# A change to a kernel

A Trainium2 kernel in raw Bass. Each change is traced through the code before it is run; then its result is given, and at the end why.

## The inputs

From the reference program:

~~~python
kernel_name = 'mk_adaln_ffn_d1_seqx_r8_5de5d0'
~~~

The reference program's inputs, by name, type and shape:

~~~text
x: float32 [32, 32, 256]
cond_2048: float32 [32, 256]
L0_cond_ada_w: float32 [256, 1536]
L0_cond_ada_b: float32 [1536]
L0_cond_qkv_w: float32 [256, 6144]
L0_cond_qkv_b: float32 [6144]
L0_cond_out_w: float32 [2048, 256]
L0_cond_out_b: float32 [256]
L0_cond_ffn_w1: float32 [256, 1024]
L0_cond_ffn_b1: float32 [1024]
L0_cond_ffn_w2: float32 [1024, 256]
L0_cond_ffn_b2: float32 [256]
L0_ffn_w1: float32 [1024, 256]
L0_ffn_g1: float32 [256]
L0_ffn_w2: float32 [1024, 256]
L0_ffn_g2: float32 [256]
L0_ffn_w3: float32 [256, 1024]
L0_ffn_g3: float32 [1024]
~~~

## The kernel

This version passes the check below. Parts that the changes do not touch are left out, as marked.

~~~python
from contextlib import ExitStack
import concourse.bass as bass
from concourse import mybir
F32 = mybir.dt.float32
F32R = mybir.dt.float32r
BF16 = mybir.dt.bfloat16
ALU = mybir.AluOpType
ACT = mybir.ActivationFunctionType
AX = mybir.AxisListType
P = 128
LN_EPS = 1e-6
RMS_EPS = 1e-8
# ... lines 13 to 24 left out
def adaln_bitffn(nc, x, cond, ada_w, ada_b, qkv_w, qkv_b, out_w, out_b, ffn_w1, ffn_b1, ffn_w2, ffn_b2,
                 w1, g1, w2, g2, w3, g3, out):
    NB, TB, D = x.shape
# ... lines 28 to 32 left out
    H = INNER // DH
    HG = 4
    NG = H // HG
    GC = HG * DH
    MLP = ffn_w1.shape[1]
    MT = MLP // P
# ... lines 39 to 60 left out
    with ExitStack() as ctx:
# ... lines 62 to 69 left out
        NBIAS = 6 * KD + 3 * H + MT
# ... lines 71 to 89 left out
        f2_hi = sb("f2_hi", [P, MT, D], F32R)
        f2_lo = sb("f2_lo", [P, MT, D], F32R)
# ... lines 92 to 110 left out
        w3t = sb("w3t", [P, MT, D], BF16)
# ... lines 112 to 122 left out
        h_hi = sb("h_hi", [P, MT, QT], F32R)
        h_lo = sb("h_lo", [P, MT, QT], F32R)
# ... lines 125 to 143 left out
        hf = work[:, 0:MT * QT].rearrange("p (m t) -> p m t", m=MT)
# ... lines 145 to 154 left out
        hqt_bf = bf_work[:, 2 * D:4 * D].bitcast(BF16).rearrange("p (m t) -> p m t", m=MT)
        hsq_dump = work[:, TW + MLP:TW + MLP + 2 * D].bitcast(BF16)
        late_h = w_stage[:, 0:2 * MLP].rearrange("p (i c) -> p i c", i=2)
        late_xa = w_stage[:, 2 * MLP:2 * MLP + 2 * D].rearrange("p (i d) -> p i d", i=2)
        late_dump = w_stage[:, 2 * MLP + 2 * D:2 * MLP + 4 * D].bitcast(BF16)
        late_rows = wo_stage[:, :, :].rearrange("p h d -> p (h d)")
        late_hq = late_rows[:, 0:2 * D].bitcast(BF16)
        late_hqt = late_rows[:, 2 * D:4 * D].bitcast(BF16).rearrange("p (m t) -> p m t", m=MT)
# ... lines 163 to 181 left out
        late_z_banks = ((wide_bank, proj_bank), (wide_bank, proj_bank))
# ... lines 183 to 297 left out
        def _(sp):
# ... lines 299 to 307 left out
            def load_next_qk(u, hg):
                for c in range(HALVES):
                    sp.wait_ge(qk_hi, HALVES * u + c + 1)
                    sp.wait_ge(qk_lo, HALVES * u + c + 1)
                    load_qk((hg + 1) % NG, c)
            def load_next_v(u, hg):
                sp.wait_ge(vw_hi, u + 1)
                sp.wait_ge(vw_lo, u + 1)
                load_v((hg + 1) % NG)
            def load_wo(hg):
                sp.dma_start(wo_stage[:, :, :], wo_d[:, hg * HG:(hg + 1) * HG, :]).then_inc(wo_in, 16)
            def load_next_wo(u, hg):
                sp.wait_ge(wo_hi_made, u + 1)
                sp.wait_ge(wo_lo_made, u + 1)
                load_wo((hg + 1) % NG)
# ... lines 323 to 370 left out
            sp.dma_start(f2_stage.rearrange("p (m c) -> p m c", m=MT), ffn2_d).then_inc(f2_in, 16)
# ... lines 372 to 383 left out
            with sp.Fori(0, NQ - 2) as g:
                Q = g + 1
                for hg in range(NG):
                    load_next_qk(NG * Q + hg, hg)
                    if hg == 1:
                        next_gate1(Q)
                    load_next_v(NG * Q + hg, hg)
                    load_next_wo(NG * Q + hg - 1, (hg - 1) % NG)
# ... lines 392 to 395 left out
            for hg in range(NG):
                if hg < NG - 1:
                    load_next_qk(NG * Q + hg, hg)
                if hg == 1:
                    next_gate1(Q)
                if hg < NG - 1:
                    load_next_v(NG * Q + hg, hg)
                load_next_wo(NG * Q + hg - 1, (hg - 1) % NG)
# ... lines 404 to 409 left out
        def _(pe):
# ... lines 411 to 418 left out
            def qk_unit(u, h, first=False):
# ... lines 420 to 425 left out
                elif not first:
# ... lines 427 to 463 left out
            def out_proj(u, t, hg):
# ... lines 465 to 469 left out
                three_pass(out_bank[:, t * D:(t + 1) * D],
                           [(at_hi[:, t, h, :], at_lo[:, t, h, :], wo_hi[:, h, :], wo_lo[:, h, :])
                            for h in range(HG)], start=(hg == 0 and t == 0),
                           stop=(hg == NG - 1 and t == 1)).then_inc(out_mm, 1)
# ... lines 474 to 512 left out
            def tern_turn(p):
# ... lines 514 to 518 left out
                for b in range(2):
                    dst = (wide_bank[0], turn_bank)[b][:, :].bitcast(BF16)
                    for m in range(MT):
# ... lines 522 to 527 left out
            for hg in range(NG):
# ... lines 529 to 553 left out
                elif hg == 1:
                    tern_totals()
                elif hg == 3:
# ... lines 557 to 564 left out
            def ffn1(b, banks=wide_bank):
                pe.wait_ge(f1_lo_made, KD)
                pe.wait_ge(x2_hi_made, b + 1)
                pe.wait_ge(x2_lo_made, b + 1)
                for m in range(MT):
                    pair = m // 2
                    if m % 2 == 0 and pair >= 2:
                        pe.wait_ge(gelu_done, MT * b + 2 * (pair - 1))
                    cols = slice(m * P, (m + 1) * P)
                    mm = three_pass(banks[pair % 2][:, (m % 2) * QT:(m % 2 + 1) * QT],
                                    [(f1_hi[:, k, cols], f1_lo[:, k, cols], x2_hi[:, k, :], x2_lo[:, k, :])
                                     for k in range(KD)])
                    if m % 2 == 1:
                        mm.then_inc(ffn1_mm, 1)
            def ffn2(b, t):
                pe.wait_ge(h_hi_made, (MT // 2) * (b + 1))
                pe.wait_ge(h_lo_made, (MT // 2) * (b + 1))
                pe.wait_ge(f2_lo_made, 2)
                pe.wait_ge(x2_scaled, b + 1)
                tok = slice(t * P, (t + 1) * P)
                three_pass(ffn2_bank[t][:, 0:D],
                           [(h_hi[:, m, tok], h_lo[:, m, tok], f2_hi[:, m, :], f2_lo[:, m, :])
                            for m in range(MT)]).then_inc(ffn2_mm, 1)
            def end_ffn2(b):
                last = MT // 2 - 1
                for j in range(MT // 2):
                    pe.wait_ge(h_hi_made, (MT // 2) * b + j + 1)
                    pe.wait_ge(h_lo_made, (MT // 2) * b + j + 1)
# ... lines 593 to 600 left out
            def q_turn(b, t):
                pe.wait_ge(q_ready, 2 * b + t + 1)
                pe.wait_ge(ffn2_read, 2 * b + 2)
                if t == 1:
                    pe.wait_ge(q_kept, 2 * b + 1)
                dst = turn_bank[:, t * D:(t + 1) * D].bitcast(BF16)
                for i in range(2):
                    for k in range(KD):
                        mm = pe.transpose(dst[:, (i * KD + k) * P:(i * KD + k + 1) * P],
                                          q_bf[:, t, i, k * P:(k + 1) * P], ident_bf[:, :])
                mm.then_inc(q_turned, 1)
            def z_product(b, t, c, banks=wide_bank, read=None):
                if c == 0:
                    pe.wait_ge(q_kept, 2 * b + t + 1)
                if read is not None:
                    pe.wait_ge(h_ready, 4 * b + read)
                for i in range(2):
                    for k in range(KD):
                        mm = pe.matmul(banks[i][:, :], qt_bf[:, t, i * KD + k, :], w12t[:, i, k, c * MC:(c + 1) * MC],
                                       start=(k == 0), stop=(k == KD - 1))
                mm.then_inc(z_mm, 1)
            def hq_turn(b, t, dst=turn_bank, rows=hq_bf):
# ... lines 623 to 627 left out
                for m in range(MT):
# ... lines 629 to 631 left out
            def last_product(b, t, dst, rows=hqt_bf):
                pe.wait_ge(hq_kept, 2 * b + t + 1)
                for m in range(MT):
                    mm = pe.matmul(dst[:, 0:D], rows[:, m, :], w3t[:, m, :], start=(m == 0), stop=(m == MT - 1))
                mm.then_inc(last_mm, 1)
            with pe.Fori(0, NQ - 2) as g:
                u = NG * (g + 1)
                x1_wait(g + 1)
                for h in range(HG):
                    qk_unit(u, h)
                v_unit(u, 0)
                for t in range(2):
                    attend(u - 1, t)
                v_unit(u, 1)
                for t in range(2):
                    out_proj(u - 1, t, NG - 1)
                for t in range(2):
                    score(u, t)
                for h in range(HG - 1):
                    qk_unit(u + 1, h)
                x2_turn(g)
                qk_unit(u + 1, HG - 1)
                v_unit(u + 1, 0)
                for t in range(2):
                    attend(u, t)
                v_unit(u + 1, 1)
                ffn1(g)
                pe.wait_ge(out_read, 2 * (g + 1))
                for t in range(2):
                    out_proj(u, t, 0)
                for t in range(2):
                    score(u + 1, t)
                for t in range(2):
                    ffn2(g, t)
                for h in range(HG):
                    qk_unit(u + 2, h)
                v_unit(u + 2, 0)
                for t in range(2):
                    attend(u + 1, t)
                v_unit(u + 2, 1)
                q_turn(g, 0)
                z_product(g, 0, 0)
                out_proj(u + 1, 0, 1)
                z_product(g, 0, 1, read=1)
                out_proj(u + 1, 1, 1)
                q_turn(g, 1)
                z_product(g, 1, 0, read=2)
                for t in range(2):
                    score(u + 2, t)
                z_product(g, 1, 1, read=3)
                for h in range(HG):
                    qk_unit(u + 3, h)
                for t in range(2):
                    v_unit(u + 3, t)
                hq_turn(g, 0)
                for t in range(2):
                    attend(u + 2, t)
                pe.wait_ge(h_ready, 4 * g + 4)
                last_product(g, 0, wide_bank[0])
                for t in range(2):
                    out_proj(u + 2, t, 2)
                hq_turn(g, 1)
                for t in range(2):
                    score(u + 3, t)
                last_product(g, 1, wide_bank[1])
            a, b = NQ - 2, NQ - 1
            for hg in range(NG):
                u = NG * b + hg
                if hg == 0:
                    x1_wait(b)
                for h in range(HG):
                    qk_unit(u, h)
                    if hg == 1 and h == HG - 2:
                        x2_turn(a)
                v_unit(u, 0)
                for t in range(2):
# ... lines 708 to 732 stand in the diff
                pe.wait_ge(h_ready, 4 * a + 3)
                last_product(a, t, wide_bank[t], late_hqt)
            pe.wait_ge(hq_kept, 2 * b)
            for t in range(2):
                q_turn(b, t)
                for c in range(2):
                    if t + c == 0:
                        pe.wait_ge(h_ready, 4 * b)
                    elif t == 1 and c == 0:
                        pe.wait_ge(out_ready, 2 * b)
                    z_product(b, t, c, end_z_banks[t][c], read=1 if t + c == 2 else None)
            for t in range(2):
                hq_turn(b, t, end_hq_bank[t])
                last_product(b, t, end_last_bank[t])
        @block.vector
        def _(dve):
            own = Count(startup_steps)
            def after(n):
                dve.wait_ge(startup_steps, n)
            dve.wait_ge(ident_made, 2)
            dve.tensor_copy(ident_bf[:, :], ident[:, :]).then_inc(ident_bf_made, 1)
            def x_stats(i):
                dve.wait_ge(x_in[i], 16)
                for t in (2 * i, 2 * i + 1):
                    n = own.up(dve.bn_stats(bn[:, t, :], xin[:, t, :]))
                for t in (2 * i, 2 * i + 1):
                    after(n)
                    n = own.up(dve.bn_aggr(mv[:, t, :], bn[:, t, :]))
                after(n)
                dve.tensor_scalar(var_eps[:, 2 * i:2 * i + 2], mv[:, 2 * i:2 * i + 2, 1], LN_EPS, None,
                                  ALU.add).then_inc(var_ready, 1)
            def x_norm(i):
                dve.wait_ge(rstd_ready, i + 1)
                if i >= 2:
                    dve.wait_ge(x_turned, i - 1)
                for t in (2 * i, 2 * i + 1):
                    dve.tensor_scalar(xn[:, t % 4, :], xin[:, t, :], mv[:, t, 0:1], rstd[:, t:t + 1], ALU.subtract,
                                      ALU.mult).then_inc(xn_ready, 1)
            def x1_scale(i):
                def cols(j):
                    return ada_t[:, j:j + KD, i * QB:(i + 1) * QB].unsqueeze(3).broadcast_to([P, KD, QB, TB])
                dve.wait_ge(x_turned, i + 1)
                place = (i - 1) % NQ
                d4 = x1[:, :, place * QT:(place + 1) * QT].rearrange("p k (b t) -> p k b t", b=QB)
                s4 = (turn_bank, wide_bank[0])[i % 2][:, :].rearrange("p (k b t) -> p k b t", k=KD, b=QB)
                n = own.up(dve.tensor_tensor(d4, s4, cols(KD), ALU.mult))
                after(n)
                dve.tensor_tensor(d4, d4, cols(0), ALU.add).then_inc(x1_ready, 1)
            def x1_split(Q, place):
                src = x1[:, :, bass.ds(place * QT, QT)]
                dve.tensor_copy(x1_hi[:, :, :], src).then_inc(x1_hi_made, 1)
                dve.wait_ge(x1_hi_made, Q + 1)
                dve.tensor_tensor(x1_lo[:, :, :], src, x1_hi[:, :, :].bitcast(F32), ALU.subtract).then_inc(x1_lo_made, 1)
            def ada_columns(i, src):
                dve.wait_ge(ada_mm, i + 1)
                dst = ada_t[:, 2 * KD * i:2 * KD * (i + 1), :]
                first = 3 * KD * i
                n = own.up(dve.tensor_tensor(
                    dst, src[:, 0:2 * KD * NB].rearrange("p (j b) -> p j b", j=2 * KD),
                    bias_cols[:, first:first + 2 * KD].unsqueeze(2).broadcast_to([P, 2 * KD, NB]), ALU.add))
                after(n)
                dve.tensor_scalar(dst[:, KD:, :], dst[:, KD:, :], 1.0, None, ALU.add).then_inc(ada_made, 1)
            def split_qk(u, c, first=False):
                s = slice(c * CH, (c + 1) * CH)
                dve.wait_ge(qkw_in[c], 32 * (u + 1))
                if not first:
                    dve.wait_ge(projected, NPROJ * (u - 1) + 2 * (c + 1))
                dve.tensor_copy(w_hi[:, s], w_stage[:, s]).then_inc(qk_hi, 1)
# ... lines 801 to 832 left out
            def keep_v(u, hg, t, first=False):
                dve.wait_ge(projected, NPROJ * u + HG + t + 1)
                if not first:
                    dve.wait_ge(attended, 2 * u - 1 + t)
                dve.tensor_tensor(v_sb[:, t, :], proj_bank[t][:, :], bv_row[:, hg * GC:(hg + 1) * GC],
                                  ALU.add).then_inc(v_kept, 1)
# ... lines 839 to 890 left out
            for t in range(2):
                keep_v(0, 0, t, first=True)
# ... lines 893 to 906 left out
            for t in range(2):
                keep_v(1, 1, t)
# ... lines 909 to 918 left out
            for t in range(2):
                keep_v(2, 2, t)
# ... lines 921 to 930 left out
            for t in range(2):
                keep_v(3, 3, t)
            dve.wait_ge(projected, NPROJ * NG)
# ... lines 934 to 939 left out
            def residual(b, steps, xa=xa):
                dve.wait_ge(gate1_in, 16 * BPT * (b + 1))
                dve.wait_ge(out_mm, 2 * NG * (b + 1))
# ... lines 943 to 975 left out
            def h_high(b, j):
                dve.wait_ge(gelu_done, MT * b + 2 * j + 2)
                dve.tensor_copy(h_hi[:, 2 * j:2 * j + 2, :], hf[:, 2 * j:2 * j + 2, :]).then_inc(h_hi_made, 1)
            def ffn_residual(b, t, rows=None, xa=xa):
                src = ffn2_bank[t][:, 0:D] if rows is None else rows
                if t == 0:
                    dve.wait_ge(gate2_in, 16 * BPT * (b + 1))
                dve.wait_ge(ffn2_mm, 2 * b + (t + 1 if rows is None else 2))
                dve.tensor_tensor(ffn_tmp, src, b2_row[:, :], ALU.add).then_inc(ffn2_read, 1)
                dve.wait_ge(ffn2_read, 2 * b + t + 1)
                dve.tensor_tensor(ffn_tmp, ffn_tmp, gate2[:, t, :], ALU.mult).then_inc(gate2_read, 1)
                dve.wait_ge(gate2_read, 2 * b + t + 1)
                dve.tensor_tensor(xa[:, t, :], xa[:, t, :], ffn_tmp, ALU.add).then_inc(xc_ready, 1)
                dve.wait_ge(xc_ready, 2 * b + t + 1)
            def quantise_max(b, t, steps, xa=xa):
                xc = xa[:, t, :]
                n = steps.up(dve.tensor_tensor(xg[:, t], xc.unsqueeze(1).broadcast_to([P, 2, D]), g12_row[:, :, :],
                                               ALU.mult))
                ffn_after(n)
                maxima = steps.up(dve.tensor_reduce(amax[:, t, :], xg[:, t], AX.X, ALU.max, apply_absolute_value=True))
                dve.wait_ge(sq_ready, 2 * b + t + 1)
                dve.tensor_scalar(mean_sq[:, t:t + 1], sq_sum[:, t:t + 1], 1.0 / D, RMS_EPS, ALU.mult,
                                  ALU.add).then_inc(ms_ready, 1)
                return maxima
            def quantise_round(b, t, steps, maxima):
                dve.wait_ge(rms_ready, 2 * b + t + 1)
                ffn_after(maxima)
                n = steps.up(dve.tensor_scalar(qmax[:, t, :], amax[:, t, :], rms[:, t:t + 1], QUANT_FLOOR, ALU.mult,
                                               ALU.max))
                ffn_after(n)
                n = steps.up(dve.reciprocal(qrec[:, t, :], qmax[:, t, :]))
                ffn_after(n)
                n = steps.up(dve.tensor_scalar(qscale[:, t, :], qrec[:, t, :], rms[:, t:t + 1], 127.0, ALU.mult,
                                               ALU.mult))
                dve.wait_ge(ln_done, 1)
                steps.up(dve.scalar_tensor_tensor(deq[:, t, :], qmax[:, t, :], 0.5 / 127.0, alpha[:, 0:2], ALU.mult,
                                                  ALU.mult))
                ffn_after(n)
                for i in range(2):
                    dve.tensor_scalar(xg[:, t, i, :], xg[:, t, i, :], qscale[:, t, i:i + 1], ROUND, ALU.mult,
                                      ALU.add).then_inc(q_rounded, 1)
            def hidden(b, t, c, banks=wide_bank, h_sb=h_sb):
                cols = slice(c * MC, (c + 1) * MC)
                dve.wait_ge(silu_done, 4 * b + 2 * t + c + 1)
                dve.scalar_tensor_tensor(h_sb[:, t, cols], banks[1][:, :], deq[:, t, 1:2], swish[:, cols],
                                         ALU.mult, ALU.mult).then_inc(h_ready, 1)
            def hidden_max(b, t, steps, h_sb=h_sb):
                h = h_sb[:, t, :]
                dve.wait_ge(h_ready, 4 * b + 2 * t + 2)
                dve.wait_ge(hsq_ready, 2 * b + t + 1)
                dve.tensor_scalar(hmean_sq[:, t:t + 1], hsq_sum[:, t:t + 1], 1.0 / MLP, RMS_EPS, ALU.mult,
                                  ALU.add).then_inc(hms_ready, 1)
                dve.wait_ge(g3_in, 16)
                n = steps.up(dve.tensor_tensor(h, h, g3_row[:, :], ALU.mult))
                ffn_after(n)
                return steps.up(dve.tensor_reduce(hamax[:, t:t + 1], h, AX.X, ALU.max, apply_absolute_value=True))
            def hidden_round(b, t, steps, maximum, h_sb=h_sb):
                h = h_sb[:, t, :]
                dve.wait_ge(hrms_ready, 2 * b + t + 1)
                ffn_after(maximum)
                n = steps.up(dve.tensor_scalar(hqmax[:, t:t + 1], hamax[:, t:t + 1], hrms[:, t:t + 1], QUANT_FLOOR,
                                               ALU.mult, ALU.max))
                ffn_after(n)
                n = steps.up(dve.reciprocal(hqrec[:, t:t + 1], hqmax[:, t:t + 1]))
                ffn_after(n)
                n = steps.up(dve.tensor_scalar(hqscale[:, t:t + 1], hqrec[:, t:t + 1], hrms[:, t:t + 1], 127.0,
                                               ALU.mult, ALU.mult))
                steps.up(dve.tensor_scalar(hdeq[:, t:t + 1], hqmax[:, t:t + 1], 0.5 / 127.0, alpha[:, 2:3], ALU.mult,
                                           ALU.mult))
                ffn_after(n)
                dve.tensor_scalar(h, h, hqscale[:, t:t + 1], ROUND, ALU.mult, ALU.add).then_inc(hq_rounded, 1)
# ... lines 1047 to 1051 left out
            with dve.Fori(0, NQ - 2) as g:
                u = NG * (g + 1)
# ... lines 1054 to 1064 left out
                for t in range(2):
                    keep_v(u, 0, t)
# ... lines 1067 to 1081 left out
                keep_v(u + 1, 1, 0)
                for j in range(MT // 2):
                    h_high(g, j)
                keep_v(u + 1, 1, 1)
                split_v(u + 2)
                split_wo(u + 1)
                for t in range(2):
                    softmax_shift(u + 1, t)
                for t in range(2):
                    ffn_residual(g, t)
                    softmax_norm(u + 1, t)
                maxima = [quantise_max(g, t, steps) for t in range(2)]
                for t in range(2):
                    quantise_round(g, t, steps, maxima[t])
                for t in range(2):
                    at_low(u + 1, t)
                for c in range(HALVES):
                    split_qk(u + 3, c)
                keep_v(u + 2, 2, 0)
                hidden(g, 0, 0)
                keep_v(u + 2, 2, 1)
                hidden(g, 0, 1)
                split_wo(u + 2)
                hidden(g, 1, 0)
                softmax_shift(u + 2, 0)
                split_v(u + 3)
                softmax_shift(u + 2, 1)
                hidden(g, 1, 1)
                hidden_round(g, 0, steps, hidden_max(g, 0, steps))
                for t in range(2):
                    softmax_norm(u + 2, t)
                maximum = hidden_max(g, 1, steps)
                for t in range(2):
                    at_low(u + 2, t)
                hidden_round(g, 1, steps, maximum)
                split_qk(u + 4, 0)
                split_qk(u + 4, 1)
                for t in range(2):
                    keep_v(u + 3, 3, t)
                dve.wait_ge(projected, NPROJ * (u + NG))
                x1_split(g + 2, g + 1)
                for t in range(2):
                    output(g, t, wide_bank[t])
            assert steps.n == FFN_STEPS, steps.n
            a, b = NQ - 2, NQ - 1
            u = NG * b
            steps = Count(ffn_steps, FFN_STEPS * a)
            for t in range(2):
                softmax_shift(u - 1, t)
            split_v(u)
            split_wo(u - 1)
            for t in range(2):
                softmax_norm(u - 1, t)
            for c in range(HALVES):
                split_qk(u + 1, c)
            for t in range(2):
                at_low(u - 1, t)
            for t in range(2):
                keep_v(u, 0, t)
            split_v(u + 1)
            residual(a, steps)
            for t in range(2):
                softmax_shift(u, t)
            for t in range(2):
                x2_norm(a, t)
            split_wo(u)
            for t in range(2):
                softmax_norm(u, t)
            x2_scale(a)
            x2_low(a)
            for c in range(HALVES):
# ... lines 1153 to 1160 stand in the diff
                softmax_shift(u + 1, t)
            for t in range(2):
                softmax_norm(u + 1, t)
# ... lines 1164 to 1169 stand in the diff
            split_v(u + 3)
            split_wo(u + 2)
            for t in range(2):
# ... lines 1173 to 1218 stand in the diff
            for c in range(2):
                hidden(b, 0, c, end_z_banks[0][c])
            maximum = hidden_max(b, 0, steps)
            hidden(b, 1, 0, end_z_banks[1][0])
            hidden_round(b, 0, steps, maximum)
            hidden(b, 1, 1, end_z_banks[1][1])
            hidden_round(b, 1, steps, hidden_max(b, 1, steps))
            for t in range(2):
                output(b, t, end_last_bank[t])
        @block.scalar
        def _(act):
            def keep_qk(u, hg, h):
                act.wait_ge(projected, NPROJ * u + h + 1)
                for s, dst in enumerate((q_t, k_t)):
                    c = QKVB + s * H + hg * HG + h
                    act.activation(dst[:, h, :], proj_bank[h % 2][:, s * QT:(s + 1) * QT], ACT.Identity,
                                   bias=bias_cols[:, c:c + 1]).then_inc(qk_kept, 1)
            def gather(u, t):
                act.wait_ge(scored, 2 * u + t + 1)
                src = att_bank[t][:, :].rearrange("p (h c) -> p h c", h=HG)
                for j in range(BPT):
                    r = slice(j * TB, (j + 1) * TB)
                    act.copy(scores[r, t, :, :], src[r, :, r]).then_inc(gathered, 1)
            def exponent(u, t):
                act.wait_ge(shifted, 2 * u + t + 1)
                act.activation(scores[:, t, :, :], scores[:, t, :, :], ACT.Exp, scale=SM_SCALE).then_inc(exp_done, 1)
            def at_high(u, t):
                act.wait_ge(attended, 2 * u + t + 1)
                act.copy(at_hi[:, t, :, :], att_bank[t][:, :].rearrange("p (h c) -> p h c", h=HG)).then_inc(at_hi_made, 1)
            def keep_and_exponent(u, hg):
                keep_qk(u, hg, 0)
                exponent(u - 1, 0)
                keep_qk(u, hg, 1)
                exponent(u - 1, 1)
                keep_qk(u, hg, 2)
                keep_qk(u, hg, 3)
            def tern_abs(p):
                i = TERN_ORDER[p]
                act.wait_ge(tern_in[i], 16)
                if p >= 1:
                    act.wait_ge(abs_ready, p)
                act.activation(abs_dump, tern_stage[i], ACT.Abs, accum_out=abs_sum[:, i:i + 1]).then_inc(abs_ready, 1)
            act.wait_ge(cols_made, 2)
            for h in range(HG):
                keep_qk(0, 0, h)
            tern_abs(0)
            for t in range(2):
                gather(0, t)
            def tern_keep(p):
                i = TERN_ORDER[p]
                for b in range(2):
                    act.wait_ge(tern_turned, 2 * p + b + 1)
                    src = (wide_bank[0], turn_bank)[b][:, :].bitcast(BF16)
                    if i < 2:
                        ins = act.copy(w12t[:, i, b, :], src)
                    else:
                        ins = act.copy(w3t[:, :, b * P:(b + 1) * P], src.rearrange("p (m c) -> p m c", m=MT))
                    ins.then_inc(tern_kept, 1)
            def high_f1(k):
                act.wait_ge(f1_in[k], 16)
                act.copy(f1_hi[:, k, :], f1_stage[k]).then_inc(f1_hi_made, 1)
            keep_and_exponent(1, 1)
            for t in range(2):
                at_high(0, t)
            tern_abs(1)
            tern_abs(2)
            for t in range(2):
                gather(1, t)
# ... lines 1287 to 1299 left out
            for j in range(2):
                m = slice(j * MT // 2, (j + 1) * MT // 2)
                act.copy(f2_hi[:, m, :], f2_stage.rearrange("p (m c) -> p m c", m=MT)[:, m, :]).then_inc(f2_hi_made, 1)
# ... lines 1303 to 1310 left out
            def gelu(b, banks=wide_bank):
                act.wait_ge(f2_lo_made, 2)
                for m in range(MT):
                    act.wait_ge(ffn1_mm, (MT // 2) * b + m // 2 + 1)
                    act.activation(hf[:, m, :], banks[m // 2 % 2][:, (m % 2) * QT:(m % 2 + 1) * QT], ACT.Gelu,
                                   bias=bias_cols[:, B1 + m:B1 + m + 1]).then_inc(gelu_done, 1)
            def square(b, t, xa=xa):
                act.wait_ge(xc_ready, 2 * b + t + 1)
                if t == 1:
                    act.wait_ge(sq_ready, 2 * b + 1)
                act.activation(sq_dump, xa[:, t, :], ACT.Square, accum_out=sq_sum[:, t:t + 1]).then_inc(sq_ready, 1)
            def convert(b, t):
                act.wait_ge(q_rounded, 2 * (2 * b + t + 1))
                act.activation(q_bf[:, t], xg[:, t], ACT.Copy, bias=-ROUND).then_inc(q_ready, 1)
            def keep_q(b, t):
                act.wait_ge(q_turned, 2 * b + t + 1)
                act.copy(qt_bf[:, t, :, :], turn_bank[:, t * D:(t + 1) * D].bitcast(BF16).rearrange(
                    "p (j t) -> p j t", j=2 * KD)).then_inc(q_kept, 1)
            def silu(b, t, c, banks=wide_bank):
                act.wait_ge(z_mm, 4 * b + 2 * t + c + 1)
                if t == 1:
                    act.wait_ge(h_ready, 4 * b + c + 1)
                act.activation(swish[:, c * MC:(c + 1) * MC], banks[0][:, :], ACT.Silu,
                               scale=deq[:, t, 0:1]).then_inc(silu_done, 1)
            def square_hidden(b, t, h_sb=h_sb, dump=hsq_dump):
                act.wait_ge(h_ready, 4 * b + 2 * t + 2)
                act.wait_ge(q_ready, 2 * b + 2)
                if t == 1:
                    act.wait_ge(hsq_ready, 2 * b + 1)
                act.activation(dump, h_sb[:, t, :], ACT.Square, accum_out=hsq_sum[:, t:t + 1]).then_inc(hsq_ready, 1)
            def convert_hidden(b, t, h_sb=h_sb, rows=hq_bf):
                act.wait_ge(hq_rounded, 2 * b + t + 1)
                if t == 1:
                    act.wait_ge(hq_turned, 2 * b + 1)
                act.activation(rows, h_sb[:, t, :], ACT.Copy, bias=-ROUND).then_inc(hq_ready, 1)
            def keep_hq(b, t, src=turn_bank, dst=hqt_bf):
                act.wait_ge(hq_turned, 2 * b + t + 1)
                if t == 1:
                    act.wait_ge(last_mm, 2 * b + 1)
                act.copy(dst, src[:, :].bitcast(BF16).rearrange("p (m t) -> p m t", m=MT)).then_inc(hq_kept, 1)
            with act.Fori(0, NQ - 2) as g:
                u = NG * (g + 1)
                keep_and_exponent(u, 0)
                for t in range(2):
                    at_high(u - 1, t)
                for t in range(2):
                    gather(u, t)
                keep_qk(u + 1, 1, 0)
                keep_qk(u + 1, 1, 1)
                for t in range(2):
                    exponent(u, t)
                keep_qk(u + 1, 1, 2)
                keep_qk(u + 1, 1, 3)
                x2_high(g)
                for t in range(2):
                    at_high(u, t)
                gelu(g)
                for t in range(2):
                    gather(u + 1, t)
                for t in range(2):
                    exponent(u + 1, t)
                for t in range(2):
                    square(g, t)
                    keep_qk(u + 2, 2, t)
                keep_qk(u + 2, 2, 2)
                keep_qk(u + 2, 2, 3)
                convert(g, 0)
                for t in range(2):
                    at_high(u + 1, t)
                keep_q(g, 0)
                convert(g, 1)
                silu(g, 0, 0)
                silu(g, 0, 1)
                keep_q(g, 1)
                square_hidden(g, 0)
                silu(g, 1, 0)
                for t in range(2):
                    gather(u + 2, t)
                silu(g, 1, 1)
                for t in range(2):
                    exponent(u + 2, t)
                for h in range(HG):
                    keep_qk(u + 3, 3, h)
                square_hidden(g, 1)
                convert_hidden(g, 0)
                keep_hq(g, 0)
                for t in range(2):
                    at_high(u + 2, t)
                convert_hidden(g, 1)
                keep_hq(g, 1)
                for t in range(2):
                    gather(u + 3, t)
            a, b = NQ - 2, NQ - 1
            for hg in range(NG):
                u = NG * b + hg
                keep_and_exponent(u, hg)
                if hg == 1:
# ... lines 1408 to 1432 stand in the diff
            convert_hidden(a, 0, late_h, late_hq)
            keep_hq(a, 0, dst=late_hqt)
            for t in range(2):
                convert(b, t)
            convert_hidden(a, 1, late_h, late_hq)
            keep_hq(a, 1, dst=late_hqt)
            keep_q(b, 0)
            for c in range(2):
                silu(b, 0, c, end_z_banks[0][c])
            keep_q(b, 1)
            square_hidden(b, 0)
            for c in range(2):
                silu(b, 1, c, end_z_banks[1][c])
            square_hidden(b, 1)
            for t in range(2):
                convert_hidden(b, t)
                keep_hq(b, t, end_hq_bank[t])
        @block.gpsimd
        def _(pool):
            pool.memset(ident[:, :], 0.0).then_inc(ident_made, 1)
            pool.wait_ge(ident_made, 1)
            pool.affine_select(out=ident[:, :], in_=ident[:, :], compare_op=ALU.not_equal, fill=1.0, base=0,
                               pattern=[[-1, P]], channel_multiplier=1).then_inc(ident_made, 1)
            pool.memset(minus_half[:, :], -0.5).then_inc(const_made, 1)
            pool.memset(ones[:, :], 1.0).then_inc(const_made, 1)
            pool.memset(probs_t[:, :, :, :].rearrange("p a b c -> p (a b c)"), 0.0).then_inc(probs_zeroed, 1)
            pool.wait_ge(const_made, 2)
            def inv_sqrt(dst, src, made):
                pool.tensor_tensor(dst, src, minus_half[:, 0:src.shape[1]], ALU.pow).then_inc(made, 1)
            def x_rstd(i):
                pool.wait_ge(var_ready, i + 1)
                inv_sqrt(rstd[:, 2 * i:2 * i + 2], var_eps[:, 2 * i:2 * i + 2], rstd_ready)
            def low_half(u, c):
                s = slice(c * CH, (c + 1) * CH)
                pool.wait_ge(qk_hi, HALVES * u + c + 1)
                pool.tensor_tensor(w_lo[:, s], w_stage[:, s], w_hi[:, s].bitcast(F32), ALU.subtract).then_inc(qk_lo, 1)
            def low_qk(u):
                for c in range(HALVES):
                    low_half(u, c)
            def low_v(u):
                pool.wait_ge(vw_hi, u + 1)
                pool.tensor_tensor(w_lo[:, SLOT:], w_stage[:, SLOT:], w_hi[:, SLOT:].bitcast(F32),
                                   ALU.subtract).then_inc(vw_lo, 1)
            def low_wo(u):
                pool.wait_ge(wo_hi_made, u + 1)
                pool.tensor_tensor(wo_lo[:, :, :], wo_stage[:, :, :], wo_hi[:, :, :].bitcast(F32),
                                   ALU.subtract).then_inc(wo_lo_made, 1)
            def low_f1(k):
                pool.wait_ge(f1_hi_made, k + 1)
                pool.tensor_tensor(f1_lo[:, k, :], f1_stage[k], f1_hi[:, k, :].bitcast(F32),
                                   ALU.subtract).then_inc(f1_lo_made, 1)
            x_rstd(0)
            low_qk(0)
            x_rstd(1)
            low_v(0)
            low_qk(1)
            low_v(1)
            low_wo(0)
            x_rstd(2)
            x_rstd(3)
            for u in range(1, NG):
                low_qk(u + 1)
                if u + 1 < NG:
                    low_v(u + 1)
                    low_wo(u)
                if u >= 2:
                    low_f1(u - 2)
            for j in range(2):
                m = slice(j * MT // 2, (j + 1) * MT // 2)
                pool.wait_ge(f2_hi_made, j + 1)
                pool.tensor_tensor(f2_lo[:, m, :], f2_stage.rearrange("p (m c) -> p m c", m=MT)[:, m, :],
                                   f2_hi[:, m, :].bitcast(F32), ALU.subtract).then_inc(f2_lo_made, 1)
            def x2_rstd(b):
                for t in range(2):
                    pool.wait_ge(var2_ready, 2 * b + t + 1)
                    inv_sqrt(rstd[:, t:t + 1], var_eps[:, t:t + 1], rstd2_ready)
            def h_low(b):
                for j in range(MT // 2):
                    m = slice(2 * j, 2 * j + 2)
                    pool.wait_ge(h_hi_made, (MT // 2) * b + j + 1)
                    pool.tensor_tensor(h_lo[:, m, :], hf[:, m, :], h_hi[:, m, :].bitcast(F32),
                                       ALU.subtract).then_inc(h_lo_made, 1)
            def rms_of(b, t):
                pool.wait_ge(ms_ready, 2 * b + t + 1)
                inv_sqrt(rms[:, t:t + 1], mean_sq[:, t:t + 1], rms_ready)
            def hidden_rms(b, t):
                pool.wait_ge(hms_ready, 2 * b + t + 1)
                inv_sqrt(hrms[:, t:t + 1], hmean_sq[:, t:t + 1], hrms_ready)
            with pool.Fori(0, NQ - 2) as g:
                u = NG * (g + 1)
                low_v(u)
                low_wo(u - 1)
                low_qk(u + 1)
                low_v(u + 1)
                x2_rstd(g)
                low_wo(u)
                low_qk(u + 2)
                h_low(g)
                low_v(u + 2)
                low_wo(u + 1)
                for t in range(2):
                    rms_of(g, t)
                low_qk(u + 3)
                low_wo(u + 2)
                hidden_rms(g, 0)
                low_v(u + 3)
                hidden_rms(g, 1)
                low_half(u + 4, 0)
                low_half(u + 4, 1)
            a, b = NQ - 2, NQ - 1
            for hg in range(NG):
# ... lines 1544 to 1558 stand in the diff
                hidden_rms(a, t)
            for t in range(2):
                hidden_rms(b, t)
_INS = ["x", "cond_2048", "L0_cond_ada_w", "L0_cond_ada_b", "L0_cond_qkv_w", "L0_cond_qkv_b", "L0_cond_out_w",
        "L0_cond_out_b", "L0_cond_ffn_w1", "L0_cond_ffn_b1", "L0_cond_ffn_w2", "L0_cond_ffn_b2", "L0_ffn_w1",
        "L0_ffn_g1", "L0_ffn_w2", "L0_ffn_g2", "L0_ffn_w3", "L0_ffn_g3"]
_OUT = ((32, 32, 256), "float32")
def kernel(**inputs):
    import numpy as np
    import concourse.bacc as bacc
    from concourse.bass_utils import run_bass_kernel_spmd
    nc = bacc.Bacc("TRN2", target_bir_lowering=False, num_devices=1)
    arrays, args = {}, []
    for name in _INS:
        a = np.ascontiguousarray(inputs[name])
        arrays[f"in_{name}"] = a
        args.append(nc.dram_tensor(f"in_{name}", a.shape, mybir.dt.from_np(a.dtype), kind="ExternalInput").ap())
    shape, dtype = _OUT
    args.append(nc.dram_tensor("out_0", shape, mybir.dt.from_np(np.dtype(dtype)), kind="ExternalOutput").ap())
    adaln_bitffn(nc, *args)
    r = run_bass_kernel_spmd(nc, [arrays], core_ids=[0])
    return r.results[0]["out_0"]
~~~

## The check

Each version is built for the chip and then run in the instruction-level simulator with its race detector on. The run must end, and the outputs must be finite and agree with the reference within bounds. A version can fail by a data race, a semaphore race, a deadlock, NaN or inf, wrong values, a read of memory that it has not written, or a refusal by the build. The simulator fills memory that was never written with NaN and refuses most reads of bytes that still belong to an earlier tile.

## Change 1, to the kernel above

~~~diff
--- before.py
+++ after.py
@@ -708,25 +708,27 @@
                     attend(u - 1, t)
                 v_unit(u, 1)
                 if hg == 1:
+                    ffn1(a)
                     pe.wait_ge(out_read, 2 * b)
-                if hg == NG - 1:
-                    ffn1(a)
                 for t in range(2):
                     out_proj(u - 1, t, (hg - 1) % NG)
                 for t in range(2):
                     score(u, t)
-            for t in range(2):
-                ffn2(a, t)
+                if hg == 1:
+                    for t in range(2):
+                        ffn2(a, t)
+            q_turn(a, 0)
+            for c in range(2):
+                z_product(a, 0, c, late_z_banks[0][c])
+            q_turn(a, 1)
             for t in range(2):
                 attend(u, t)
             for t in range(2):
                 out_proj(u, t, NG - 1)
+            for c in range(2):
+                z_product(a, 1, c, late_z_banks[1][c], read=c + 1)
             x2_turn(b, att_bank[0])
             ffn1(b, end_ffn1_bank)
-            for t in range(2):
-                q_turn(a, t)
-                for c in range(2):
-                    z_product(a, t, c, late_z_banks[t][c], read=c + 1 if t == 1 else None)
             end_ffn2(b)
             for t in range(2):
                 hq_turn(a, t, rows=late_hq)
@@ -1153,8 +1155,10 @@
                 split_qk(u + 2, c)
             for t in range(2):
                 at_low(u, t)
-            for t in range(2):
-                keep_v(u + 1, 1, t)
+            keep_v(u + 1, 1, 0)
+            for j in range(MT // 2):
+                h_high(a, j)
+            keep_v(u + 1, 1, 1)
             split_v(u + 2)
             split_wo(u + 1)
             for t in range(2):
@@ -1164,6 +1168,8 @@
             for c in range(HALVES):
                 split_qk(u + 3, c)
             for t in range(2):
+                ffn_residual(a, t)
+            for t in range(2):
                 at_low(u + 1, t)
             for t in range(2):
                 keep_v(u + 2, 2, t)
@@ -1173,46 +1179,41 @@
                 softmax_shift(u + 2, t)
             for t in range(2):
                 softmax_norm(u + 2, t)
+            maxima = [quantise_max(a, t, steps) for t in range(2)]
             for t in range(2):
                 at_low(u + 2, t)
             for t in range(2):
+                quantise_round(a, t, steps, maxima[t])
+            for t in range(2):
                 keep_v(u + 3, 3, t)
-            for j in range(MT // 2):
-                h_high(a, j)
             u = u + 3
             for t in range(2):
                 softmax_shift(u, t)
             split_wo(u)
             for t in range(2):
                 softmax_norm(u, t)
+            hidden(a, 0, 0, late_z_banks[0][0], late_h)
             for t in range(2):
                 at_low(u, t)
-            ffn_residual(a, 0)
-            ffn_residual(a, 1)
+            hidden(a, 0, 1, late_z_banks[0][1], late_h)
             residual(b, steps, late_xa)
-            maxima = [quantise_max(a, 0, steps), None]
             for t in range(2):
                 x2_norm(b, t, late_xa)
-            maxima[1] = quantise_max(a, 1, steps)
             x2_scale(b, att_bank[0])
             x2_low(b)
-            for t in range(2):
-                quantise_round(a, t, steps, maxima[t])
+            for c in range(2):
+                hidden(a, 1, c, late_z_banks[1][c], late_h)
             for j in range(MT // 2):
                 m = slice(2 * j, 2 * j + 2)
                 h_high(b, j)
                 dve.wait_ge(h_hi_made, (MT // 2) * b + j + 1)
                 dve.tensor_tensor(h_lo[:, m, :], hf[:, m, :], h_hi[:, m, :].bitcast(F32), ALU.subtract).then_inc(h_lo_made, 1)
-            for t in range(2):
-                for c in range(2):
-                    hidden(a, t, c, late_z_banks[t][c], late_h)
+            hidden_round(a, 0, steps, hidden_max(a, 0, steps, late_h), late_h)
             for t in range(2):
                 ffn_residual(b, t, out_bank[:, t * D:(t + 1) * D], late_xa)
             maxima = [quantise_max(b, t, steps, late_xa) for t in range(2)]
-            maximum = hidden_max(a, 0, steps, late_h)
             for t in range(2):
                 quantise_round(b, t, steps, maxima[t])
-            hidden_round(a, 0, steps, maximum, late_h)
             hidden_round(a, 1, steps, hidden_max(a, 1, steps, late_h), late_h)
             for t in range(2):
                 output(a, t, wide_bank[t])
@@ -1408,25 +1409,28 @@
                     x2_high(a)
                 for t in range(2):
                     at_high(u - 1, t)
-                if hg == NG - 1:
+                if hg == 1:
                     gelu(a)
                 for t in range(2):
                     gather(u, t)
+                if hg == 2:
+                    for t in range(2):
+                        square(a, t)
+            for t in range(2):
+                convert(a, t)
             for t in range(2):
                 exponent(u, t)
+            keep_q(a, 0)
+            silu(a, 0, 0, late_z_banks[0][0])
+            silu(a, 0, 1, late_z_banks[0][1])
+            keep_q(a, 1)
             for t in range(2):
                 at_high(u, t)
-            for t in range(2):
-                square(a, t)
+            square_hidden(a, 0, late_h, late_dump)
+            for c in range(2):
+                silu(a, 1, c, late_z_banks[1][c])
             x2_high(b)
-            for t in range(2):
-                convert(a, t)
             gelu(b, end_ffn1_bank)
-            for t in range(2):
-                keep_q(a, t)
-                for c in range(2):
-                    silu(a, t, c, late_z_banks[t][c])
-            square_hidden(a, 0, late_h, late_dump)
             square_hidden(a, 1, late_h, late_dump)
             for t in range(2):
                 square(b, t, late_xa)
@@ -1544,15 +1548,16 @@
                 u = NG * b + hg
                 low_v(u)
                 low_wo(u - 1)
+                if hg == 2:
+                    h_low(a)
                 if hg < NG - 1:
                     low_qk(u + 1)
                 if hg == 0:
                     x2_rstd(a)
-            h_low(a)
+            for t in range(2):
+                rms_of(a, t)
             low_wo(u)
             x2_rstd(b)
-            for t in range(2):
-                rms_of(a, t)
             for t in range(2):
                 rms_of(b, t)
             for t in range(2):
~~~

### Trace

1. Hunks in diff order.
- PE, hg loop: `ffn1(a)` moves from hg 3 to hg 1 and `ffn2(a,t)` moves into hg 1. Touches `wide_bank`, `ffn2_bank`, `h_hi/h_lo_made`.
- PE, after the loop: `q_turn(a,0)`, `z_product(a,0,c)` and `q_turn(a,1)` go ahead of `attend(u,t)`. `z_product(a,1,c)` goes ahead of `x2_turn(b)` and `ffn1(b)`. Touches `turn_bank`, `wide_bank`, `proj_bank`.
- DVE, u+1 part: `h_high(a,j)` between the two `keep_v`.
- DVE, next: `ffn_residual(a,t)` after `split_qk(u+3)`.
- DVE, rest: `quantise_max(a)`, `quantise_round(a)` and `hidden(a,...)` earlier. `hidden_round(a,0, hidden_max(a,0))` now stands before `ffn_residual(b)` and `quantise_max(b)`.
- ACT: `gelu(a)` at hg 1, `square(a)` at hg 2, `convert`, `keep_q` and `silu` of a earlier, `x2_high(b)` and `gelu(b)` later.
- Pool: `h_low(a)` at hg 2, `rms_of(a,t)` before `low_wo(u)`. `rms_of(b)` and `hidden_rms(a)` keep their places.

2. Numbers. x is taken as (32, 32, 256) like the output, and `QT` as two 128-token tiles, giving NQ = 4, a = 2, b = 3. The last units are u = 12 to 15. The arguments below hold symbolically for any NQ.

3. `ffn1(a)` at hg 1. It waits `x2_hi_made`/`x2_lo_made` ≥ 3. `x2_turn(a)` is issued in the same hg at h == 2, and ACT runs `x2_high(a)` at hg 1 before `gelu(a)`. From pair 2 on, PE waits `gelu_done`. ACT reaches `gelu(a)` after `at_high(12,t)`, whose `attended` comes from `attend(12)`, issued before `ffn1(a)`. `gather(13)` follows gelu and needs `score(13)`, issued after `ffn1(a)`. No cycle.

4. `ffn2(a)` at the end of hg 1 waits `h_lo_made`, and Pool issues `h_low(a)` only at hg 2, after `low_v(14)` and `low_wo(13)`. Can those wait on PE work behind `ffn2(a)`? DVE runs `h_high(a,0..3)`, `keep_v(13,1)`, `split_v(14)`, `split_wo(13)`. The bodies of the last two are left out. What they would have to protect is the v weights of unit 13 and the wo weights of `out_proj(12)`, and both PE uses precede `ffn2(a)`. The first DVE step waiting directly on unit 14's `projected` is `split_qk(15)`, with `projected` ≥ NPROJ*14 + 2(c+1), and it comes after both splits. SP's loads for these units wait only on halves of units 12 and 13 in the printed lines. This closes as far as printed.

5. `ffn_residual(a,t)` waits `ffn2_mm` ≥ 5 and 6. PE needs `h_lo_made` for that, from Pool's `h_low(a)`, which needs `h_high(a,j)` and the splits, and these precede. `gate2_in` for a comes from SP lines left out and unchanged. `square(a,t)` at hg 2 on ACT waits `xc_ready`. At that point DVE needs `ffn2(a)`, which PE has issued before unit 14. Closed.

6. Does `z_product(a,0,1)` into `proj_bank` overwrite the v results of unit 15 before `keep_v(15,t)` reads them? It now stands before `attend(15)`. Its c == 0 predecessor waits `q_kept` ≥ 5, from `keep_q(a,0)`. ACT issues that after `exponent(15,1)`, which waits `shifted` ≥ 32, from `softmax_shift(15,1)`. DVE issues that after `keep_v(15,1)`, and the Trainium skill's PSUM page calls the ScalarE and VectorE queues strict FIFO. The reads precede the increment. Closed by `act.wait_ge(shifted, 2 * u + t + 1)`.

7. `late_h` is `w_stage[:, 0:2*MLP]`. DVE first writes it in `hidden(a,0,0)`, which waits `silu_done`, itself behind `z_mm`. PE issued that after unit 15's projections, which need the low halves, so the Pool reads of the stage are over. The inner waits of `qk_unit` and `v_unit` are partly left out, but the products take `w_lo` as an operand. `late_dump`, written by `square_hidden(a,0)`, lies past `late_xa` and is disjoint from it by its slice. No fault found.

8. `rms_of(a,t)` on Pool: it needs `ms_ready` ≥ 5 and 6 from `quantise_max(a,t)`. Pool gets there after `low_v(15)` and `low_wo(14)`, whose splits stand on DVE before the quantise step. DVE's `quantise_round(a)` then gets `rms_ready`. ACT's `convert(a,t)` follows `gather(15)`, and PE's `score(15)` precedes `q_turn(a,0)`. No cycle.

9. `x2_rstd(b)` on Pool waits `var2_ready` ≥ 7 and 8, from the x2 statistics in DVE's `residual(b)`/`x2_norm(b)` stretch, whose bodies are partly left out. `residual(b)` waits `out_mm` ≥ 2*NG*4 = 32, from `out_proj(15,t)`. PE reaches these after `attend(15)`, before `z_product(a,1,c)`. The `read=1` of `z_product(a,1,0)` needs `h_ready` ≥ 9, from `hidden(a,0,0)`, which DVE issues before `residual(b)`. `read=2` needs 10, from `hidden(a,0,1)`, also before. Closed.

10. `hidden_round(a,0)`: where does its `hrms_ready` come from? The DVE order is now
`hidden_round(a, 0, steps, hidden_max(a, 0, steps, late_h), late_h)`, then `ffn_residual(b, t, ...)`, then `maxima = [quantise_max(b, t, steps, late_xa) ...]`.
`hidden_max(a,0)` waits `h_ready` ≥ 4a+2 and `hsq_ready` ≥ 2a+1 = 5. ACT supplies the latter by `square_hidden(a,0)` before `gelu(b)`, so it passes and raises `hms_ready` to 5. `hidden_round(a,0)` then executes `dve.wait_ge(hrms_ready, 2 * b + t + 1)`, that is ≥ 5.

11. The increments of `hrms_ready` come from `hidden_rms` on Pool. The loop runs NQ - 2 = 2 times with two calls each and leaves 4. The fifth is `hidden_rms(a,0)`. Pool's order after the change is `rms_of(a,t)`, `low_wo(15)`, `x2_rstd(b)`, `rms_of(b,0)`, `rms_of(b,1)`, `hidden_rms(a,t)`, `hidden_rms(b,t)`. `rms_of(b,0)` executes `pool.wait_ge(ms_ready, 2 * b + t + 1)`, that is ≥ 7.

12. `ms_ready` is raised only in `quantise_max`: 4 from the loop, 2 from `quantise_max(a,t)`, total 6. The seventh is `quantise_max(b,0)`, which DVE issues behind `hidden_round(a,0)`. So DVE waits for Pool's `hidden_rms(a,0)`, Pool waits at `rms_of(b,0)` for DVE's `quantise_max(b,0)`, and neither can go on. The old DVE order put `quantise_max(b,t)` before any `hrms_ready` wait of a, matching Pool's order. Could another engine supply either count? ACT and PE raise neither in the printed lines; `ms_ready` and `hrms_ready` have one printed producer each. The cycle does not depend on timing.

13. Remaining places. `gelu(b, end_ffn1_bank)` after `silu(a,1,c)` on ACT: those silus need `z_mm`, which PE issues before `ffn1(b)`. `silu(a,1,0)` waits `h_ready` ≥ 9 and `silu(a,1,1)` waits ≥ 10, both met. `h_high(b)` then passes. The `end_ffn1_bank` definition is left out. Everything up to `hidden_round(a,0)` can run.

14. Weighing. No unordered access was found before the stall. The `proj_bank` reuse is held by the exponent-to-`keep_q` order. The DVE/Pool cycle on `hrms_ready` ≥ 5 and `ms_ready` ≥ 7 is met on every schedule. The forecast is a deadlock in the epilogue.

Verdict before the run: it deadlocks (chance of passing: 3 in 100).

### Result

The version deadlocked.

~~~text
DeadlockException: Deadlock detected!
simulate(): machine quiescent with 13 timeline(s) still parked — deadlock:
  Core 0: DVE waits for PL, PL waits for DVE.
  The program has branches, so an instruction said to be still to come may never run.
  Core 0: DVE is stuck at I-3995 (EventSemaphore, just before kernel.py:1038): hrms_ready (Sem208) is 4 and must be >= 5. PL I-5025 (TensorTensor, kernel.py:1465) would add 1, but comes 2 instructions after I-5021, where PL is stuck; 3 more instructions would add to it.
  Core 0: PL is stuck at I-5021 (TensorTensor, kernel.py:1465): ms_ready (Sem197) is 6 and must be >= 7. DVE I-4023 (TensorScalarPtr, kernel.py:999) would add 1, but comes 16 instructions after I-3995, w
~~~

## Trying a fix

Steps 10 to 12 found this fault. The message gives DVE `hrms_ready` 4, needing 5, and Pool `ms_ready` 6, needing 7, then is cut. The repair must put `hidden_rms(a, 0)` before `rms_of(b, t)`, keeping the earlier `hidden_round(a, 0, ...)`; `hidden_rms(a, 1)` must stay behind.

~~~diff
--- before.py
+++ after.py
@@ -1559,8 +1559,8 @@
             low_wo(u)
             x2_rstd(b)
+            hidden_rms(a, 0)
             for t in range(2):
                 rms_of(b, t)
-            for t in range(2):
-                hidden_rms(a, t)
+            hidden_rms(a, 1)
             for t in range(2):
                 hidden_rms(b, t)
~~~

Pool now meets `hms_ready` 5, `ms_ready` 7 and 8, then `hms_ready` 6, the order in which DVE raises them, and each call still runs once, so no count changes. `hidden_max(a, 0)` needs nothing from Pool behind `x2_rstd(b)`. The main risk is a second fault past the old stall: reuse of `xg`, `late_h` or a bank through left-out definitions. The waits on `z_mm`, `silu_done` and `q_ready` appear to cover those, so a pass is likely. Chance of passing: 85 in 100.

The patched version passed the check.

The run confirms that the new Pool order lets DVE and Pool pass, and it met no second fault; the patched version was not run on a chip. The patch cures the fault without adding order: `rms_of(b, 0)` could not pass before DVE's `quantise_max(b, 0)` in any case. It gives up no part of the change. The pass covers the moved calls only together.

## Why change 1 failed

The deciding rule comes from the code: each engine meets its waits in program order, so two engines stall for good when each one's missing increment lies behind the other's wait. Before the change, DVE ran `quantise_max(b, t)` ahead of its first wait on a result of `hidden_rms(a, t)`, which matched Pool's order of `rms_of(b, t)` ahead of `hidden_rms(a, t)`. A chip would hang too, since the Trainium skill's page on debugging hangs names unsatisfiable semaphore waits as a cause; not run.

The trace in hindsight. The forecast was right, and steps 10 to 12 decided it. The message bears out NQ = 4, which step 2 only took from shapes: with two `hidden_rms` calls per trip, a count of 4 means two trips. Steps 4, 5, 7, 9 and 13 rested partly on left-out lines: the split bodies, the SP gate loads, the unit waits, the residual and x2 bodies, and the `end_ffn1_bank` definition. The patched version ran to its end under the race detector, so the doubts about stalls in steps 3 to 5, 8 and 9 and about the reuse in steps 6 and 7 showed no fault in that run.

To carry over. When a change moves a stage that waits on another engine's result past other stages, write the orders of both engines side by side. Check that no increment which one engine awaits stands, in the other engine, behind a wait whose own increment lies behind the first engine's wait. The two orders need not be the same as long as no such cycle closes, and a cycle can also run through more than two engines.
